# Up-projection moved ahead of the small-value selection, with new phase order, pool sizes and a PSUM scratch tile in the feed-forward plan

A Trainium2 kernel in Tile, reviewed for correctness before it was run.

## The reference

~~~python
import numpy as np
import jax
import jax.numpy as jnp
def _softmax(x, axis=-1):
    return jax.nn.softmax(x, axis=axis)
def _gelu(x):
    return jax.nn.gelu(x, approximate=True)
def _silu(x):
    return jax.nn.silu(x)
def _sigmoid(x):
    return jax.nn.sigmoid(x)
def _layernorm(x, axis=-1, eps=1e-05):
    m = jnp.mean(x, axis=axis, keepdims=True)
    v = jnp.var(x, axis=axis, keepdims=True)
    return (x - m) / jnp.sqrt(v + eps)
def _scatter_add(tgt, idx, src, axis=0):
    return tgt.at[idx].add(src)
def _segment_sum(src, seg, n):
    return jax.ops.segment_sum(src, seg, n)
kernel_name = 'mk_perceiver_d1_seqx_r4_887c45'
def setup_inputs(seed: int=0):
    np.random.seed(seed)
    _w = jnp.asarray
    def _rec_inputs():
        import jax
        import jax.numpy as jnp
        _rk = jax.random.key(seed)
        x = -0.0003929 + 0.9999 * jax.random.normal(jax.random.fold_in(_rk, 1), (16, 64, 1024), jnp.float32)
        _lenS = 64 - jax.random.randint(jax.random.fold_in(_rk, 7), (16,), 0, max(1, 64 // 4) + 1, jnp.int32)
        _lenS2 = 1601 - jax.random.randint(jax.random.fold_in(_rk, 8), (16,), 0, max(1, 1601 // 4) + 1, jnp.int32)
        _ctx_1024P = jax.random.normal(jax.random.fold_in(_rk, 11), (16, 16, 256), jnp.float32)
        _ctx_1024c = jax.random.dirichlet(jax.random.fold_in(_rk, 511), 0.3 * jnp.ones((16,), jnp.float32), (16, 1601))
        _ctx_1024t = jnp.einsum('bsk,bkd->bsd', _ctx_1024c, _ctx_1024P)
        _ctx_1024t = _ctx_1024t * jax.lax.rsqrt(jnp.mean(jnp.square(_ctx_1024t)) + 1e-12) * 0.953939
        ctx_1024 = -1.39393e-06 + 0.999914 * (_ctx_1024t + 0.3 * jax.random.normal(jax.random.fold_in(_rk, 611), (16, 1601, 256), jnp.float32))
        _validS = jnp.arange(64)[None, :] < _lenS[:, None]
        _validS2 = jnp.arange(1601)[None, :] < _lenS2[:, None]
        _causal = jnp.tril(jnp.ones((64, 64), dtype=bool))
        mask_SxS2_ff0 = jnp.where(jnp.ones((64, 1601), dtype=bool), 0.0, -1000000000.0).astype(jnp.float32)
        return (x, ctx_1024, mask_SxS2_ff0)
    x, ctx_1024, mask_SxS2_ff0 = _rec_inputs()
    def _L0_xattn_setup():
        import math
        import jax, jax.numpy as jnp
        import numpy as np
        N_HEADS = 32
        N_KV_HEADS = 8
        N_REP = N_HEADS // N_KV_HEADS
        HEAD_DIM = 1024 // N_HEADS
        key = jax.random.key(seed)
        kq, kk, kv = jax.random.split(key, 3)
        B, S, T = (2, 512, 512)
        q = jax.random.normal(kq, (B, S, N_HEADS * HEAD_DIM), dtype=jnp.float32)
        k = jax.random.normal(kk, (B, T, N_KV_HEADS * HEAD_DIM), dtype=jnp.float32)
        v = jax.random.normal(kv, (B, T, N_KV_HEADS * HEAD_DIM), dtype=jnp.float32)
        mask = jnp.zeros((S, T), dtype=jnp.float32)
        return {'q': q, 'k': k, 'v': v, 'start_pos': 0, 'mask': mask}
    _L0_xattn_all = _L0_xattn_setup()
    _L0_xattn_in = {k: v for k, v in _L0_xattn_all.items() if k in ()}
    del _L0_xattn_all
    def _L0_attn_setup():
        import jax, jax.numpy as jnp
        import numpy as np
        K_FACTOR = 0.5
        key = jax.random.key(seed)
        k1, k2, k3, k4 = jax.random.split(key, 4)
        B, S, H, I = (1, 512, 1024, 2752)
        x = jax.random.normal(k1, (B, S, H), dtype=jnp.float32)
        w_gate = jax.random.normal(k2, (I, H), dtype=jnp.float32) * 0.02
        w_up = jax.random.normal(k3, (I, H), dtype=jnp.float32) * 0.02
        w_down = jax.random.normal(k4, (H, I), dtype=jnp.float32) * 0.02
        return {'x': x, 'w_gate': w_gate, 'w_up': w_up, 'w_down': w_down}
    _L0_attn_all = _L0_attn_setup()
    _L0_attn_in = {k: v for k, v in _L0_attn_all.items() if k in ('w_gate', 'w_up', 'w_down')}
    del _L0_attn_all
    def _L0_ffn_setup():
        import jax, jax.numpy as jnp
        import numpy as np
        B_, S, D = (4, 1024, 1024)
        E, R, O = (8, 16, 1024)
        TOP_K = 2
        SCALING = 8.0 / R
        key = jax.random.key(seed)
        ks = jax.random.split(key, 5)
        x = jax.random.normal(ks[0], (B_, S, D), dtype=jnp.float32)
        router_w = jax.random.normal(ks[1], (E, D), dtype=jnp.float32) * (1.0 / np.sqrt(D))
        router_b = jax.random.normal(ks[2], (E,), dtype=jnp.float32) * 0.01
        A = jax.random.normal(ks[3], (E, R, D), dtype=jnp.float32) * (1.0 / np.sqrt(D))
        Bm = jax.random.normal(ks[4], (E, O, R), dtype=jnp.float32) * 0.02
        return {'x': x, 'router_w': router_w, 'router_b': router_b, 'A': A, 'Bm': Bm}
    _L0_ffn_all = _L0_ffn_setup()
    _L0_ffn_in = {k: v for k, v in _L0_ffn_all.items() if k in ('router_w', 'router_b', 'A', 'Bm')}
    del _L0_ffn_all
    return {'x': x, 'ctx_1024': ctx_1024, 'mask_SxS2_ff0': mask_SxS2_ff0, 'L0_attn_w_gate': _L0_attn_in['w_gate'], 'L0_attn_w_up': _L0_attn_in['w_up'], 'L0_attn_w_down': _L0_attn_in['w_down'], 'L0_ffn_router_w': _L0_ffn_in['router_w'], 'L0_ffn_router_b': _L0_ffn_in['router_b'], 'L0_ffn_A': _L0_ffn_in['A'], 'L0_ffn_Bm': _L0_ffn_in['Bm']}
def reference(x, ctx_1024, mask_SxS2_ff0, L0_attn_w_gate, L0_attn_w_up, L0_attn_w_down, L0_ffn_router_w, L0_ffn_router_b, L0_ffn_A, L0_ffn_Bm):
    import jax
    import jax.numpy as jnp
    def _L0_xattn_ref(q, k, v, start_pos, mask):
        import math
        import jax, jax.numpy as jnp
        import numpy as np
        N_HEADS = 32
        N_KV_HEADS = 8
        N_REP = N_HEADS // N_KV_HEADS
        HEAD_DIM = 1024 // N_HEADS
        b, s, _ = q.shape
        t = k.shape[1]
        xq = q.reshape(b, s, N_KV_HEADS, N_REP, HEAD_DIM)
        xk = k.reshape(b, t, N_KV_HEADS, HEAD_DIM)
        xv = v.reshape(b, t, N_KV_HEADS, HEAD_DIM)
        scores = jnp.einsum('bsgrd,btgd->bgrst', xq, xk) / math.sqrt(HEAD_DIM)
        scores = scores + mask
        probs = jax.nn.softmax(scores.astype(jnp.float32), axis=-1).astype(q.dtype)
        out = jnp.einsum('bgrst,btgd->bsgrd', probs, xv)
        return out.reshape(b, s, N_HEADS * HEAD_DIM)
    def _L0_attn_ref(x, w_gate, w_up, w_down):
        import jax, jax.numpy as jnp
        import numpy as np
        K_FACTOR = 0.5
        s = jax.nn.silu(jnp.einsum('bsh,ih->bsi', x, w_gate))
        B, S, I = s.shape
        k = int(K_FACTOR * I)
        _, idx = jax.lax.top_k(-jnp.abs(s), k)
        flat = s.reshape(B * S, I)
        rows = jnp.arange(B * S)[:, None]
        flat = flat.at[rows, idx.reshape(B * S, k)].set(0.0)
        s = flat.reshape(B, S, I)
        s = s * jnp.einsum('bsh,ih->bsi', x, w_up)
        return jnp.einsum('bsi,hi->bsh', s, w_down)
    def _L0_ffn_ref(x, router_w, router_b, A, Bm):
        import jax, jax.numpy as jnp
        import numpy as np
        B_, S, D = (4, 1024, 1024)
        E, R, O = (8, 16, 1024)
        TOP_K = 2
        SCALING = 8.0 / R
        flat = x.reshape(-1, x.shape[-1])
        N = flat.shape[0]
        logits = flat @ router_w.T + router_b
        probs = jax.nn.softmax(logits, axis=-1)
        topv, topi = jax.lax.top_k(probs, TOP_K)
        gates = topv / jnp.sum(topv, axis=-1, keepdims=True)
        w = jnp.zeros((N, E), dtype=flat.dtype).at[jnp.arange(N)[:, None], topi].add(gates)
        h = jnp.einsum('nd,erd->ner', flat, A)
        hw = h * w[:, :, None]
        out = jnp.einsum('ner,eor->no', hw, Bm) * SCALING
        return out.reshape(*x.shape[:-1], O)
    x = x + _L0_xattn_ref(_layernorm(x, axis=-1), ctx_1024, ctx_1024, 0, mask_SxS2_ff0)
    x = x + _L0_attn_ref(_layernorm(x, axis=-1), L0_attn_w_gate, L0_attn_w_up, L0_attn_w_down)
    x = x + _L0_ffn_ref(_layernorm(x, axis=-1), L0_ffn_router_w, L0_ffn_router_b, L0_ffn_A, L0_ffn_Bm)
    return x
_drawn_inputs = setup_inputs
def setup_inputs(seed=0):
    import zlib
    import numpy as np
    out = dict(_drawn_inputs(seed))
    spreads = {'mask_SxS2_ff0': (0.0, 0.8)}
    factors = {'L0_ffn_router_w': 2.84, 'L0_ffn_router_b': 8.0}
    for name, (base, spread) in spreads.items():
        noise = np.random.default_rng([zlib.crc32(name.encode()), seed]).standard_normal(out[name].shape)
        drawn = base * np.exp(spread * noise) if base else spread * noise
        out[name] = jnp.asarray(drawn.astype(out[name].dtype))
    for name, factor in factors.items():
        out[name] = (out[name] * factor).astype(out[name].dtype)
    return out
~~~

## The kernel before

This version passed the check below.

Parts that the change does not touch are left out, as marked.

~~~python
import math
from contextlib import ExitStack
import concourse.bass as bass
import concourse.tile as tile
from concourse import mybir
from concourse.masks import make_identity
from concourse._compat import with_exitstack
F32 = mybir.dt.float32
I32 = mybir.dt.int32
BF16 = mybir.dt.bfloat16
I16 = mybir.dt.int16
U8 = mybir.dt.uint8
AF = mybir.ActivationFunctionType
ALU = mybir.AluOpType
AX = mybir.AxisListType
PSUM = bass.MemoryType.PSUM
P = 128
B, S, D = 16, 64, 1024
T, C = 1601, 256
HD = 32
NT = B * S // P
NTC = (T + P - 1) // P
TL = T - (NTC - 1) * P
PARTS = [(0, 289), (289, 801), (801, 1089), (1089, T)]
NCH = len(PARTS)
I = 2752
IC = 344
NIC = I // IC
NH = D // P
NIB = (I + P - 1) // P
NCC = NIC // 2
NB = NIB // 2
PARTS_D = [(0, 3), (3, 6), (6, 9), (9, NB)]
HC = D // 2
WC = 3 * HC
GW, DW = NCC * (NH // 2) * IC, NB * HC
NU = 16
assert I % 2 == 0
K_ZERO = I // 2
E, R = 8, 16
SCALING = 8.0 / R
EPS = 1e-5
LOWEST = -3.0e38
# ... lines 44 to 58 left out
):
    nc = tc.nc
    const = ctx.enter_context(tc.tile_pool(name="const", bufs=1))
    dram = ctx.enter_context(
        tc.tile_pool(name="dram", bufs=1, space=bass.MemoryType.DRAM)
    )
    small = ctx.enter_context(tc.tile_pool(name="small", bufs=4))
    ident = const.tile([P, P], F32, name="ident")
    make_identity(nc, ident)
    neg_half = const.tile([P, 1], F32, name="neg_half")
# ... lines 69 to 79 left out
    class Norm:
        def __init__(self, xt, name):
            self.xt, self.name = xt, name
            self.st = small.tile([P, 2, 6], F32, tag="st", name=f"st_{name}")
        def half(self, j):
            dve.bn_stats(self.st[:, j, :], self.xt[:, j * 512 : (j + 1) * 512])
        def end(self):
            name = self.name
            mv = small.tile([P, 2], F32, tag="mv", name=f"mv_{name}")
            dve.bn_aggr(mv, self.st)
            ve = small.tile([P, 1], F32, tag="ve", name=f"ve_{name}")
            dve.tensor_scalar(ve, mv[:, 1:2], EPS, None, ALU.add)
            rstd = small.tile([P, 1], F32, tag="rstd", name=f"rstd_{name}")
            pool.tensor_tensor(rstd, ve, neg_half, ALU.pow)
            self.mean, self.rstd = mv[:, 0:1], rstd
    early, late = ExitStack(), ExitStack()
    def new_pool(stack, name, bufs, side="left", space=bass.MemoryType.SB):
        return stack.enter_context(
            tc.tile_pool(name=name, bufs=bufs, side=side, space=space, reuse_waits="tile")
        )
    ps_o = new_pool(ctx, "ps_o", 1, "left", PSUM)
    ffn = ctx.enter_context(ExitStack())
    a1 = new_pool(early, "a1", 1)
    ktp = new_pool(early, "kT", 3)
    qtp = new_pool(early, "qT", 2)
    scp = new_pool(early, "sc", 2)
    xnp = new_pool(late, "xn", 1, "right")
    vp = new_pool(late, "v", 3, "right")
    ptp = new_pool(late, "pT", 8, "right")
    otp = new_pool(late, "oT", 2, "right")
    twp = new_pool(early, "tw", 3)
    xp = new_pool(late, "x", 3, "right")
    ps_s = new_pool(early, "ps_s", 1, "left", PSUM)
    ps_t = new_pool(early, "ps_t", 4, "right", PSUM)
    xs = [dram.tile([P, D], F32, tag=f"xs{i}", name=f"xs{i}") for i in range(NT)]
    ts = [
        dram.tile([4, P, w.shape[2]], F32, tag=f"ts{k}", name=f"ts{k}")
# ... lines 117 to 124 left out
    def sums_in(u):
        (w, _), n = sum_columns(u)
        sums[u] = twp.tile([P, 4, DW // NU], F32, tag="tw", name=f"tw{u}")[:, :, :n]
# ... lines 128 to 137 left out
    def load_x(i, parts=1):
        x[i] = xp.tile([P, D], F32, tag="x", name=f"x{i}")
# ... lines 140 to 142 left out
    mask2 = a1.tile([P, T], F32, name="mask2")
    qT, kv, oT, rs_tok = {}, {}, {}, {}
    def load_kv(b):
        kT = [ktp.tile([P, T], F32, tag="kT", name=f"kT{b}_{h}") for h in range(2)]
        v = [vp.tile([P, NTC, P], F32, tag="v", name=f"v{b}_{h}") for h in range(2)]
        full = (NTC - 1) * P
        for h in range(2):
            rows = ctx_t[b, h * P : (h + 1) * P]
            if b == h == 0:
                for t0, t1 in PARTS:
                    cols = slice(t0, t1)
                    sp_queue.dma_start(kT[h][:, cols], rows[:, cols])
                    for half in range(2):
                        sp_queue.dma_start(
                            mask2[half * S : (half + 1) * S, cols], mask[:, cols]
                        )
            else:
                sp_queue.dma_start(kT[h], rows)
        for h in range(2):
# ... lines 162 to 167 left out
    def scaled_rows(i, norm, engine):
        xn = xnp.tile([P, 2, 4, 4, HD], F32, tag="xn", name=f"xn{i}")
# ... lines 170 to 175 left out
    def turn_queries(i, xn, h):
        if h == 0:
            qT[i] = qtp.tile([P, 2, 2, 4, S], F32, tag="qt", name=f"qt{i}")
        pt = ps_t.tile([P, 4, P], F32, tag="pt", name=f"ptq{i}_{h}")
# ... lines 180 to 186 left out
    class Group:
# ... lines 188 to 191 left out
        def scores(self, c, spare=False):
            b, h, rh = self.b, self.h, self.rh
            if c == 0:
                self.sc = [
                    scp.tile([P, T], F32, tag=f"sc{g}", name=f"sc{g}_{self.name}")
                    for g in range(4)
                ]
                self.mx = small.tile([P, 4, NCH], F32, tag="mx", name=f"mx_{self.name}")
                self.sums = small.tile([P, 4], F32, tag="sums", name=f"sums_{self.name}")
# ... lines 201 to 203 left out
            homes = [[(ps_s, f"ps{g}"), (ps_t, "pt")] for g in range(3)]
            homes.append([(ps_t, "pt"), (ps_o, "po")])
            self.ps = []
            for g in range(4):
                home, tag = homes[g][spare]
                ps = home.tile([P, 512], F32, tag=tag, name=f"ps{g}_{self.name}_{c}")
                self.ps.append(ps)
            for g in range(4):
                rows = slice(g * HD, (g + 1) * HD)
# ... lines 213 to 220 left out
        def masked(self, c, heads=range(4)):
# ... lines 222 to 233 left out
            if c == NCH - 1 and 2 in heads:
                self.nm = small.tile([P, 4], F32, tag="nm", name=f"nm_{self.name}")
# ... lines 236 to 241 left out
        def turn(self, heads):
            copies, rest = [], None
            for g in heads:
                self.pT[g] = ptp.tile([P, NTC, P], F32, tag="pT", name=f"pT{g}_{self.name}")
            parts = [(g, q, q + 4) for g in heads for q in range(0, NTC - 1, 4)]
            for g, c0, c1 in parts + [(g, NTC - 1, NTC) for g in heads]:
# ... lines 248 to 250 left out
                else:
                    pt = ps_t.tile([P, 4, P], F32, tag="pt", name=f"pt{g}_{self.name}_{c0}")
# ... lines 253 to 255 left out
                for c in range(c0, c1):
                    pe.transpose(
                        pt[:w, k + c - c0, :], self.sc[g][:, c * P : c * P + w], ident
                    )
                copies.append(
                    (self.pT[g][:w, c0:c1, :], pt[:w, k : k + c1 - c0, :])
                )
            return copies
        def values(self, c0, c1):
            if c0 == 0:
                self.po = ps_o.tile([P, 512], F32, tag="po", name=f"po_{self.name}")
                self.po = self.po[:, :P]
            po, v = self.po, kv[self.b][1][self.h]
            for c in range(c0, c1):
                w = min(P, T - c * P)
                for g in range(4):
                    pe.matmul(
                        po[g * HD : (g + 1) * HD, :],
                        v[:w, c, g * HD : (g + 1) * HD],
                        self.pT[g][:w, c, :],
# ... lines 276 to 278 left out
        def keep(self):
            i, bb = self.b // 2, self.b % 2
            if bb == 0 and self.h == 0 and self.rh == 0:
                oT[i] = otp.tile([P, 2, 4, 2, S], F32, tag="oT", name=f"oT{i}")
                rs_tok[i] = small.tile([P, 2, 4, 4], F32, tag="rs", name=f"rs{i}")
            act.copy(
                oT[i][:, self.h, 2 * self.rh : 2 * self.rh + 2, bb, :],
                self.po.rearrange("p (r s) -> p r s", r=2),
            )
            for rl in range(2):
# ... lines 289 to 293 left out
    def finish_tile(i, h, home=ps_t, tag="pt"):
        if h == 0:
            att[i] = xnp.tile([P, 2, 4, 4, HD], F32, tag="xn", name=f"att{i}")
        rows = att[i][:, h]
        pt = home.tile([P, 4, P], F32, tag=tag, name=f"pto{i}_{h}")
# ... lines 299 to 319 left out
    warm = ps_t.tile([P, 4, P], F32, tag="pt", name="warm")
# ... lines 321 to 333 left out
    for n in range(ng):
# ... lines 335 to 341 left out
        if n == ng - 3:
            for j in range(2):
                x[j] = xp.tile([P, D], F32, tag="x", name=f"x{j}_f")
                sp_queue.dma_start(x[j], xs[j])
        for d in range(2):
            add = None
            long = (groups[n + 1], 2 * d + 1) if n + 1 < ng and n + d > 0 else None
            short = (groups[n + 1 + d], 2 - 2 * d) if n + 1 + d < ng else None
            if long:
                long[0].scores(long[1])
# ... lines 352 to 356 left out
            copies = group.turn((2 * d, 2 * d + 1))
            on_act = 3 if last else 5
            for copy in copies[:on_act]:
                act.copy(*copy)
# ... lines 361 to 384 left out
            if i < NT:
                if (m, d) == (4, 0):
                    norm = Norm(x[i], f"q{i}")
                if (m, d) in ((4, 0), (5, 0)):
                    norm.half(m - 4)
                if (m, d) == (5, 1):
                    norm.end()
                    xn = scaled_rows(i, norm, pool)
            if last:
                xn = first[d].tile([P, D], F32, tag=("xn", "oT")[d], name=f"xn_f{d}")
                norm = Norm(x[d], f"f{d}")
                norm.half(0)
                norm.half(1)
                norm.end()
                dve.tensor_scalar(xn, x[d], norm.mean, norm.rstd, ALU.subtract, ALU.mult)
                first_xn[d] = xn
    early.close()
    ring = new_pool(ffn, "ring", 5)
    hsp = new_pool(ffn, "hS", 3)
    sp = {0: new_pool(ffn, "s0", 2)}
    ps_g = new_pool(ffn, "ps_g", 5, "left", PSUM)
    ps_x = new_pool(ffn, "ps_x", 2, "right", PSUM)
    tmu, tmv = new_pool(ffn, "tmu", 2), new_pool(ffn, "tmv", 3)
    selp = mp = rp = sump = xdp = ra_sb = bm_sb = rb_sb = None
    def attention_over():
        nonlocal selp, mp, rp, sump, xdp, ra_sb, bm_sb, rb_sb
        late.close()
        sp[1] = new_pool(ffn, "s1", 4)
        sump = new_pool(ffn, "S1", 1)
        xdp = new_pool(ffn, "xd", 1)
        selp = new_pool(ffn, "sel", 1)
        mw = new_pool(ffn, "moe_w", 1)
        mp = new_pool(ffn, "moe", 1)
        rp = new_pool(ffn, "route", 2)
        ra_sb = mw.tile([P, NH, E + E * R], F32, name="ra_sb")
        nc.scalar.dma_start(ra_sb, ra)
        bm_sb = mw.tile([E * R, D], F32, name="bm_sb")
        nc.scalar.dma_start(bm_sb, bm)
        rb_sb = mw.tile([P, E], F32, name="rb_sb")
        nc.scalar.dma_start(rb_sb, router_b.to_broadcast([P, E]))
    def px_tile(shape, name):
        return ps_x.tile(shape, F32, tag="px", name=name)
    plan = Plan({"pg": 5, "px": 2, "u": 2, "v": 3, "opening": 1})
    add = plan.add
    s, hS, hs, a = {}, {}, {}, {}
    A11, A12, A22, S1, S2, S3, S4 = range(7)
    A21 = S3
    PRODUCTS = {
        1: (A11, (0, 0)), 2: (A12, (0, 2)), 3: (S4, (0, 3)), 4: (A22, (1, 2)),
        5: (S1, (1, 1)), 6: (S2, (1, 3)), 7: (S3, (1, 0)),
    }
    ORDER = [6, 1, 2, 5, 7, 3, 4]
    def weight_part(k, quarter, c0, c1, name):
        w = ring.tile([P, WC], F32, tag="w", name=name)[:, : c1 - c0]
        summed, q = quarter
        home = ts[k] if summed else (wg, wu, wd)[k]
        nc.sync.dma_start(w, home[q, :, c0:c1])
        return w
    def quad_turned(src, dst, rank, name, after):
        box, px = {}, plan.hold("px")
        def turn():
# ... lines 446 to 449 left out
        def copy():
            act.copy(dst(), box["pt"])
        t = add("PE", 0.55, turn, after, rank, takes=px)
        return add("ACT", 0.55, copy, [t], 0, frees=px)
    def normed(rows, xn, rank, name, after, margin=0.0):
        box = {}
        def stats():
            st = small.tile([P, 2, 6], F32, tag="st", name=f"st_{name}")
            for j in range(2):
                dve.bn_stats(st[:, j, :], rows()[:, j * 512 : (j + 1) * 512])
            mv = small.tile([P, 2], F32, tag="mv", name=f"mv_{name}")
            dve.bn_aggr(mv, st)
            ve = small.tile([P, 1], F32, tag="ve", name=f"ve_{name}")
            dve.tensor_scalar(ve, mv[:, 1:2], EPS, None, ALU.add)
            box.update(mv=mv, ve=ve)
        def power():
            rstd = small.tile([P, 1], F32, tag="rstd", name=f"rstd_{name}")
            pool.tensor_tensor(rstd, box["ve"], neg_half, ALU.pow)
            box["rstd"] = rstd
        def scale():
            dve.tensor_scalar(
                xn(), rows(), box["mv"][:, 0:1], box["rstd"], ALU.subtract, ALU.mult
            )
        t = add("DVE", 1.75, stats, after, rank, margin=margin)
        t = add("POOL", 0.6, power, [t], rank)
        return add("DVE", 0.85, scale, [t], rank)
    def widen(k, n, pair, rank, name, first, gated):
        i1, i2 = pair
        done = {i: [None] * NIC for i in pair}
        for c in range(NCC):
            box = {}
            banks = {p: plan.hold("pg") for p in ORDER}
            held_u, opening = plan.hold("u"), plan.hold("opening")
            def unit(p, c=c, box=box):
# ... lines 484 to 487 left out
                pg = ps_g.tile([P, HC], F32, tag="pg", name=f"pg_{name}_{c}_{p}")
                box[p] = pg[:, :IC]
                for j in range(NH // 2):
                    pe.matmul(
                        box[p], hS[n][:, factor, j, :], w[:, j * IC : (j + 1) * IC],
                        start=(j == 0), stop=(j == NH // 2 - 1),
                    )
            def home(i, half, c=c):
                return s[i][:, (half * NCC + c) * IC : (half * NCC + c + 1) * IC]
            def summed(dst, q0, q1, box=box, c=c, home=home):
                if dst == "u":
                    box[dst] = tmu.tile([P, HC], F32, tag="u", name=f"u_{name}_{c}")[:, :IC]
                elif dst not in box and not gated:
                    box[dst] = home(*dst)
                elif dst not in box:
                    box[dst] = tmv.tile([P, IC], F32, tag="v", name=f"v_{name}_{c}_{dst}")
                if q1:
                    dve.tensor_tensor(box[dst], box[q0], box[q1], ALU.add)
                else:
                    act.copy(box[dst], box[q0])
            def end(dst, box=box, home=home):
                rows = home(*dst)
                if gated:
                    pool.tensor_tensor(rows, rows, box[dst], ALU.mult)
                else:
                    act.activation(rows, rows, AF.Silu)
            def sum_task(args, deps, frees=(), takes=None, engine="DVE", f=summed):
                return add(
                    engine, 0.44, lambda: f(*args), deps, 0, takes=takes, frees=frees
                )
            def ended(dst, dep, frees=None, c=c, f=end):
                i, half = dst
                done[i][half * NCC + c] = add(
                    "POOL" if gated else "ACT", 0.9 if gated else 0.44, lambda: f(dst),
                    [dep] + ([gated[i][c]] if gated else []), 0, frees=frees,
                )
            t = {}
            for j, p in enumerate(ORDER):
                t[p] = add(
                    "PE", 2.32, lambda p=p, f=unit: f(p),
                    first(p) + ([t[ORDER[j - 1]]] if j else []), rank,
                    takes=(banks[p], None if j else opening),
                    frees=opening if p == 7 else None,
                )
            c11, c12, c21, c22 = (i1, 0), (i1, 1), (i2, 0), (i2, 1)
            held = {q: plan.hold("v") if gated else None for q in (c11, c12, c21, c22)}
            t["p1"] = sum_task((c11, 1, None), [t[1]], banks[1], held[c11], "ACT")
            t["u"] = sum_task(("u", 6, c11), [t["p1"], t[6]], banks[6], held_u)
            t["11"] = sum_task((c11, 2, c11), [t["u"], t[2]], banks[2])
            ended(c11, t["11"], held[c11])
            t["12"] = sum_task((c12, 5, "u"), [t["u"], t[5]], (), held[c12])
            t["21"] = sum_task(
# ... lines 540 to 548 left out
    def gate(pair, n, rank, after):
        i1, i2 = pair
        engine, name, cost = (dve, "DVE", 0.62) if n == 0 else (pool, "POOL", 1.25)
        turned = []
        for i in pair:
            def start(i=i):
                s[i] = sp[i % 6 > 1].tile([P, NIB * P], F32, tag="s", name=f"s{i}")
                if i == i1:
                    hS[n] = hsp.tile([P, 7, NH // 2, P], F32, tag="hS", name=f"hS{n}")
                pool.memset(s[i][:, I:], 0.0)
                if i not in first_xn:
                    nc.sync.dma_start(s[i][:, D : 2 * D], xs[i])
            t = add("POOL", 0.1, start, after(i), rank)
            if i not in first_xn:
                t = normed(
                    lambda i=i: s[i][:, D : 2 * D], lambda i=i: s[i][:, :D], min(rank, 2),
                    f"f{i}", [t], 3.0,
                )
            for half, q in enumerate((A11, A12) if i == i1 else (A21, A22)):
                turned.append(
                    quad_turned(
                        lambda i=i, half=half: first_xn.get(i, s[i])[
                            :, half * HC : (half + 1) * HC
                        ],
                        lambda q=q: hS[n][:, q], rank, f"f{i}_{half}", [t],
                    )
                )
        def summed(dst, q0, q1, op):
            return lambda: engine.tensor_tensor(
                *(hS[n][:, q].rearrange("p k t -> p (k t)") for q in (dst, q0, q1)), op
            )
        hs[n] = turned
        t11, t12, t21, t22 = turned
        t1 = add(name, cost, summed(S1, A21, A22, ALU.add), [t21, t22], rank)
        t2 = add(name, cost, summed(S2, S1, A11, ALU.subtract), [t1, t11], rank)
        t3 = add(name, cost, summed(S3, A11, A21, ALU.subtract), [t1, t11], rank)
        t4 = add(name, cost, summed(S4, A12, S2, ALU.subtract), [t2, t12], rank)
        ready = {1: t11, 2: t12, 3: t4, 4: t22, 5: t1, 6: t2, 7: t3}
        return widen(0, n, pair, rank, f"g{n}", lambda p: [ready[p]] + (p == 6) * [t1, t3], None)
    def drop_small(pair, n, gated, after):
        box = {}
        def magnitudes():
            for j, i in enumerate(pair):
                a[j] = selp.tile([P, I], F32, tag=f"a{j}", name=f"a{i}")
                rank = selp.tile([P, I], I16, tag=f"rank{j}", name=f"rank{n}_{j}")
                box[f"rank{j}"], box[f"keep{j}"] = rank, rank.bitcast(BF16)
                dve.tensor_scalar(
                    a[j].bitcast(I32), s[i][:, :I].bitcast(I32), 0x7FFFFFFF, None,
                    ALU.bitwise_and,
                )
            box["junk0"] = selp.tile([P, I], U8, tag="junk0", name=f"junk{n}")
            box["junk1"] = box["rank1"].bitcast(U8)[:, :I]
            cand = small.tile([P, 2], I32, tag="cand", name=f"cand{n}")
            dve.memset(cand, 1 << 30)
            box["cand"] = cand
            box["over"] = small.tile([P, 2], F32, tag="over", name=f"over{n}")
        t = add("DVE", 3.4, magnitudes, gated[pair[0]] + gated[pair[1]] + after, 1)
        for bit in range(30, -1, -1):
            def below():
                dve.tensor_scalar(
                    box["junk0"], a[0], box["cand"][:, 0:1].bitcast(F32),
                    float(-K_ZERO), ALU.is_lt, ALU.add,
                    accum_out=box["over"][:, 0:1],
                )
            def signs():
                act.activation(
                    box["junk1"], a[1], AF.Sign, bias=box["cand"][:, 1:2].bitcast(F32),
                    scale=-1.0, accum_out=box["over"][:, 1:2],
                )
            def settle(bit=bit):
                gone = small.tile([P, 2], I32, tag="gone", name=f"gone{n}_{bit}")
                dve.tensor_scalar(
                    gone, box["over"], 0.0, float(1 << bit), ALU.is_ge, ALU.mult
                )
                cand = small.tile([P, 2], I32, tag="cand", name=f"cand{n}_{bit}")
                dve.scalar_tensor_tensor(
                    cand, box["cand"], (1 << bit) >> 1, gone,
                    ALU.bitwise_or, ALU.bitwise_xor,
                )
                box["cand"] = cand
                box["over"] = small.tile([P, 2], F32, tag="over", name=f"over{n}_{bit}")
            t0 = add("DVE", 3.15, below, [t], 3)
            t1 = add("ACT", 2.8, signs, [t], 3)
            t = add("DVE", 0.35, settle, [t0, t1], 1)
        def one_short():
            short = small.tile([P, 1], F32, tag="short", name=f"short{n}")
            thr1 = box["cand"][:, 1:2]
            dve.tensor_scalar(
# ... lines 637 to 639 left out
            step = small.tile([P, 1], I32, tag="step", name=f"step{n}")
            dve.tensor_scalar(step, short, 0.0, None, ALU.is_lt)
            dve.tensor_tensor(thr1, thr1, step, ALU.add)
        t = add("DVE", 3.5, one_short, [t], 2)
        kept = {}
        for j, i in enumerate(pair):
            def balance(j=j):
                b = small.tile([P, 1], F32, tag="bal", name=f"bal{n}_{j}")
# ... lines 648 to 652 left out
            def ranks(j=j):
                thr = box["cand"][:, j : j + 1].bitcast(F32)
                eq = box["junk0"]
                dve.tensor_scalar(eq, a[j], thr, None, ALU.is_equal)
                dve.tensor_tensor_scan(box[f"rank{j}"], eq, eq, 0.0, ALU.add, ALU.max)
            def keep(j=j):
                rank, eq = box[f"rank{j}"], box["junk0"]
                thr = box["cand"][:, j : j + 1].bitcast(F32)
                ties = small.tile([P, 1], F32, tag="ties", name=f"ties{n}_{j}")
# ... lines 662 to 665 left out
                dve.scalar_tensor_tensor(
                    box[f"keep{j}"], a[j], thr, eq, ALU.is_gt, ALU.add
                )
            if j == 0:
                tb = [add("ACT", 2.8, lambda j=j, f=balance: f(j), [t], 2) for j in range(2)]
            t = add("DVE", 7.6, ranks, [t] + tb[j:], 2)
            t = add("DVE", 6.4, keep, [t, tb[j]], 2)
            kept[i] = []
            for c in range(NCC):
                def zero(c=c, i=i, j=j):
                    rows, keep = (
                        q[:, :I].rearrange("p (h c) -> p h c", h=2)[
                            :, :, c * IC : (c + 1) * IC
                        ]
                        for q in (s[i], box[f"keep{j}"])
                    )
                    pool.tensor_tensor(rows, rows, keep, ALU.mult)
                kept[i].append(add("POOL", 1.8, zero, [t], 0))
        return kept, t
    def turned(pair, rank, upped):
        done = {i: [] for i in pair}
        for q in range(0, NIB, 4):
            n = min(4, NIB - q)
            chunks = range(q * P // IC, min(NIC - 1, ((q + n) * P - 1) // IC) + 1)
            for i in pair:
                box, px = {}, plan.hold("px")
                def turn(q=q, n=n, i=i, box=box):
                    pt = px_tile([P, 4, P], f"ptd_{i}_{q}")
                    for c in range(q, q + n):
                        pe.transpose(
                            pt[:, c - q, :], s[i][:, c * P : (c + 1) * P], ident
                        )
                    box["pt"] = pt
                def copy(q=q, n=n, i=i, box=box):
                    act.copy(
# ... lines 701 to 703 left out
                t = add(
                    "PE", 0.12 * n + 0.1, turn, [upped[i][c] for c in chunks], rank, takes=px
                )
                done[i] += [add("ACT", 0.52, copy, [t], 0, frees=px)] * n
        return done
    def down(pair, n, rank, turns):
        i1, i2 = pair
        box = {}
        banks = {p: plan.hold("pg") for p in PRODUCTS}
        held_u, opening = plan.hold("u"), plan.hold("opening")
        def rows(quarter, j):
# ... lines 715 to 721 left out
            return s[i][:, (half * NB + b0) * P : (half * NB + b1) * P]
        def turned(i, half, j):
            b0, b1 = PARTS_D[j]
            return turns[i][half * NB + b0 : half * NB + b1]
        def summed(j, dst, q0, q1, op):
            if dst == S1 and "S1" not in box:
                box["S1"] = sump.tile([P, NB * P], F32, tag="S1", name=f"S1_{n}")
            pool.tensor_tensor(rows(dst, j), rows(q0, j), rows(q1, j), op)
        def unit(p, j):
            quarter, weight = PRODUCTS[p]
            b0, b1 = PARTS_D[j]
            if j == 0:
                box[p] = ps_g.tile([P, HC], F32, tag="pg", name=f"pd_{n}_{p}")
            if p == 1 and j == 0:
                for i in pair:
                    x[i] = xdp.tile([P, D], F32, tag=f"x{i % 2}", name=f"xd{i}")
                    nc.sync.dma_start(x[i], xs[i])
            w = weight_part(2, weight, b0 * HC, b1 * HC, f"w_d{n}_{p}_{j}")
            for b in range(b0, b1):
# ... lines 741 to 744 left out
                )
        def task(engine, cost, f, args, deps, rank=0, **kw):
            return add(engine, cost, lambda: f(*args), deps, rank, **kw)
        def sum_tasks(dst, q0, q1, op, deps):
            return [
                task("POOL", 1.0, summed, (j, dst, q0, q1, op), deps(j), rank)
                for j in range(len(PARTS_D))
            ]
        def start_u():
            box["u"] = tmu.tile([P, HC], F32, tag="u", name=f"u_d{n}")
# ... lines 755 to 760 left out
        sums = {
            5: sum_tasks(
                S1, A21, A22, ALU.add, lambda j: turned(i2, 0, j) + turned(i2, 1, j)
            )
        }
        sums[7] = sum_tasks(
            S3, A11, A21, ALU.subtract, lambda j: [sums[5][j]] + turned(i1, 0, j)
        )
        t, parts = {}, []
        def product(p, ready):
            t[p] = []
            for j, (b0, b1) in enumerate(PARTS_D):
                deps = ready(j) + parts[-1:]
                t[p].append(
                    task(
                        "PE", 0.865 * (b1 - b0), unit, (p, j), deps, rank,
                        takes=() if j else (banks[p], opening if p == 1 else None),
                        frees=opening if (p, j) == (6, 0) else None,
                    )
                )
                parts.append(t[p][-1])
        product(1, lambda j: turned(i1, 0, j))
        sums[6] = sum_tasks(
            S2, S1, A11, ALU.subtract, lambda j: [t[1][j], sums[5][j], sums[7][j]]
# ... lines 785 to 787 left out
        product(6, lambda j: [sums[6][j]])
        product(2, lambda j: turned(i1, 1, j))
        sums[3] = sum_tasks(
            S4, A12, S2, ALU.subtract, lambda j: [t[2][j], t[6][j], sums[6][j]]
        )
        product(3, lambda j: [sums[3][j]])
        product(4, lambda j: turned(i2, 1, j))
        rows_of = {11: (i1, 0), 12: (i1, 1), 21: (i2, 0), 22: (i2, 1)}
        ends = {}
        def added(q, what, frees=(), engine="DVE"):
            deps = ([ends[q]] if q in ends else []) + t[what][-1:]
            ends[q] = task(
                engine, 0.6 if engine == "DVE" else 1.25, to_x,
                (*rows_of[q], what, dve if engine == "DVE" else pool), deps, frees=frees,
            )
        added(11, 1)
# ... lines 804 to 806 left out
        added(21, 7, banks[7])
        t["p1"] = task("ACT", 0.52, start_u, (), t[1] + [ends[11]], frees=banks[1], takes=held_u)
        t["u"] = [task("DVE", 0.6, end_u, (), t[6] + [t["p1"]], frees=banks[6])]
        for q in (12, 21, 22):
            added(q, "u", held_u if q == 22 else (), "POOL")
        added(11, 2, banks[2])
        added(12, 3, banks[3])
        added(21, 4, banks[4])
        return {i1: [ends[11], ends[12]], i2: [ends[22], ends[21]]}
    def experts(i, after):
        box = {}
        def row(name, width=E):
            return rp.tile([P, width], F32, tag=name, name=f"{name}_{i}")
# ... lines 820 to 827 left out
        def logits():
            pl = px_tile([P, E + E * R], f"pl{i}")
            for k in range(NH):
                pe.matmul(
                    pl, h3T()[:, k, :], ra_sb[:, k, :],
                    start=(k == 0), stop=(k == NH - 1),
                )
            box["pl"] = pl
        def biased():
            lg, nm = row("lg"), row("nm", 1)
            dve.tensor_tensor(lg, box["pl"][:, :E], rb_sb, ALU.add)
            dve.tensor_reduce(nm, lg, AX.X, ALU.max, negate=True)
            box.update(lg=lg, nm=nm)
# ... lines 841 to 853 left out
        def weigh():
            wt = row("wt")
            dve.tensor_tensor(wt, box["p"], box["sel"], ALU.mult)
            hw = mp.tile([P, E, R], F32, tag="hw", name=f"hw{i}")
# ... lines 858 to 864 left out
        def normaliser():
            den, rden, norm = row("den", 1), row("rden", 1), row("norm", 1)
            dve.tensor_reduce(den, box["wt"], AX.X, ALU.add)
            dve.reciprocal(rden, den)
            dve.tensor_scalar(norm, rden, SCALING, None, ALU.mult)
            box["norm"] = norm
        def turn():
# ... lines 872 to 874 left out
        def copy():
            hwT = mp.tile([E * R, P], F32, tag="hwT", name=f"hwT{i}")
            act.copy(hwT, box["ph"])
            box["hwT"] = hwT
        t = normed(lambda: x[i], lambda: s[i][:, :D], 1, f"m{i}", after)
        copies, pl, ph = [], plan.hold("px"), plan.hold("px")
        for g in range(2):
            copies.append(
                quad_turned(
                    lambda g=g: s[i][:, g * HC : (g + 1) * HC],
# ... lines 885 to 890 left out
        t = add("DVE", 2.1, choose, [tb], 1)
        t = add("DVE", 0.5, weigh, [te, t], 1, frees=pl)
        add("DVE", 0.6, normaliser, [t], 1)
        t = add("PE", 0.2, turn, [t], 0, takes=ph)
        t = add("ACT", 0.3, copy, [t], 0, frees=ph)
        done = []
        for j in range(2):
            cols = slice(j * 512, (j + 1) * 512)
            py = plan.hold("px")
            def back(j=j, cols=cols):
                py = px_tile([P, 512], f"py{i}_{j}")
                pe.matmul(py, box["hwT"], bm_sb[:, cols], start=True, stop=True)
                box["py", j] = py
            def result(j=j, cols=cols):
                dve.scalar_tensor_tensor(
                    s[i][:, cols], box["py", j], box["norm"], x[i][:, cols],
                    ALU.mult, ALU.add,
                )
                nc.sync.dma_start(out[i * P : (i + 1) * P, cols], s[i][:, cols])
            tb = add("PE", 0.9, back, [t], 0, takes=py)
            done.append(add("DVE", 0.7, result, [tb], 0, frees=py))
        return done
    pairs = [(i, i + 1) for i in range(0, NT, 2)]
    order = ["g0", "g1", "g2", "u0", "d0", "u1", "g3", "d1", "u2", "d2", "u3", "d3"]
    rank = {name: 10 + 10 * j for j, name in enumerate(order)}
    gated = [gate(pairs[0], 0, rank["g0"], lambda i: [])]
    t = add("PE", 2.9, lambda: groups[-1].values(0, NTC), [], rank["g0"] - 5)
    t = add("ACT", 0.3, lambda: groups[-1].keep(), [t], 0)
    def end():
        for h in range(2):
            copy, add = finish_tile(NT - 1, h, ps_x, "px")
            act.copy(*copy)
            add()
        nc.sync.dma_start(xs[NT - 1], x[NT - 1])
        attention_over()
    over = add("PE", 1.1, end, [t] + hs[0], rank["g0"] - 5)
    gated += [gate(pairs[n], n, rank[f"g{n}"], lambda i: [over]) for n in (1, 2)]
    ends, chosen = {}, []
    for n, pair in enumerate(pairs):
        kept, t = drop_small(pair, n, gated[n], chosen)
        chosen = [t]
        upped = widen(
            1, n, pair, rank[f"u{n}"], f"u{n}",
            lambda p, kept=kept, i=pair[0]: kept[i][:1], kept,
        )
        turns = turned(pair, rank[f"u{n}"] - 1, upped)
        downed = down(pair, n, rank[f"d{n}"], turns)
        for i in pair:
            ends[i] = experts(i, downed[i])
        if n == 0:
            gated.append(
                gate(pairs[3], 3, rank["g3"], lambda i: ends[i - 6])
            )
    plan.run()
class Plan:
    class Hold:
        def __init__(self, kind):
            self.kind, self.freed_by = kind, None
    class Task:
        def __init__(self, engine, cost, emit, deps, rank, takes, margin):
            self.engine, self.cost, self.emit = engine, cost, emit
            self.deps, self.rank, self.takes, self.margin = list(deps), rank, takes, margin
            self.end = None
    def __init__(self, buffers):
        self.buffers, self.tasks = buffers, []
        self.hold = self.Hold
    def add(self, engine, cost, emit, deps, rank, takes=None, frees=None, margin=0.0):
        holds, frees = (
            [hold for hold in (h if isinstance(h, tuple) else (h,)) if hold]
            for h in (takes, frees)
        )
        task = self.Task(engine, cost, emit, deps, rank, holds, margin)
        for hold in frees:
            hold.freed_by = task
        self.tasks.append(task)
        return task
    def run(self):
        hop = 0.1
        waiting = {e: [] for e in ("PE", "DVE", "ACT", "POOL")}
        for n, task in enumerate(self.tasks):
            task.key = (task.rank, n)
            waiting[task.engine].append(task)
        for tasks in waiting.values():
            tasks.sort(key=lambda task: task.key)
# ... lines 975 to 977 left out
        def done(task, engine):
            hops = hop * (task.engine != engine)
            return task.end is not None and task.end + hops <= now + 1e-9
        def free_of(hold):
            held, count = taken[hold.kind], self.buffers[hold.kind]
            return len(held) < count or done(held[-count].freed_by, "")
        while left:
            started = False
            for engine, tasks in waiting.items():
                if free[engine] > now:
                    continue
                for task in tasks:
                    if not all(done(d, engine) for d in task.deps):
                        continue
                    if task.margin and any(d.end + task.margin > now for d in task.deps):
                        continue
                    if not all(free_of(hold) for hold in task.takes):
                        continue
                    for hold in task.takes:
                        taken[hold.kind].append(hold)
                    task.emit()
                    task.end = free[engine] = now + task.cost
# ... lines 1000 to 1003 left out
            if not started:
                later = [t for t in free.values() if t > now + 1e-9]
                now = min(later + [now + hop]) if later else now + hop
def kernel(
    x,
# ... lines 1009 to 1017 left out
):
# ... lines 1019 to 1027 left out
    def wide(w):
        w = np.asarray(w).reshape(2, NCC, IC, 2, NH // 2, P)
        return w.transpose(3, 0, 5, 1, 4, 2).reshape(4, P, GW)
    laid_out = {
# ... lines 1032 to 1044 left out
    for name, a in laid_out.items():
# ... lines 1046 to 1048 left out
        args.append(nc.dram_tensor(f"in_{name}_dram", a.shape, dt, kind="ExternalInput").ap())
    args.append(nc.dram_tensor("out_0_dram", (B * S, D), F32, kind="ExternalOutput").ap())
# ... lines 1051 to 1055 left out
~~~

## The change

The up-projection of a pair no longer waits for the threshold search. It starts once the magnitudes are copied, multiplies into the gated rows, and the keep mask is applied to the product afterwards, so TensorE has work while VectorE searches. The phase order becomes g0, u0, g1, d0, u1, g2 and so on, so two transposed-activation tiles should be enough and the freed SBUF pays for a sixth weight buffer. The search's `gone` bits move to the idle PSUM bank of the attention output.

~~~diff
--- before.py
+++ after.py
@@ -398,25 +398,26 @@
                 norm.end()
                 dve.tensor_scalar(xn, x[d], norm.mean, norm.rstd, ALU.subtract, ALU.mult)
                 first_xn[d] = xn
     early.close()
-    ring = new_pool(ffn, "ring", 5)
-    hsp = new_pool(ffn, "hS", 3)
+    ring = new_pool(ffn, "ring", 6)
+    hsp = new_pool(ffn, "hS", 2)
     sp = {0: new_pool(ffn, "s0", 2)}
     ps_g = new_pool(ffn, "ps_g", 5, "left", PSUM)
     ps_x = new_pool(ffn, "ps_x", 2, "right", PSUM)
     tmu, tmv = new_pool(ffn, "tmu", 2), new_pool(ffn, "tmv", 3)
-    selp = mp = rp = sump = xdp = ra_sb = bm_sb = rb_sb = None
+    selp = mp = rp = sump = xdp = ra_sb = bm_sb = rb_sb = marks = None
     def attention_over():
-        nonlocal selp, mp, rp, sump, xdp, ra_sb, bm_sb, rb_sb
+        nonlocal selp, mp, rp, sump, xdp, ra_sb, bm_sb, rb_sb, marks
         late.close()
         sp[1] = new_pool(ffn, "s1", 4)
         sump = new_pool(ffn, "S1", 1)
         xdp = new_pool(ffn, "xd", 1)
         selp = new_pool(ffn, "sel", 1)
         mw = new_pool(ffn, "moe_w", 1)
         mp = new_pool(ffn, "moe", 1)
         rp = new_pool(ffn, "route", 2)
+        marks = ps_o.tile([P, 512], F32, tag="po", name="marks").bitcast(I32)
         ra_sb = mw.tile([P, NH, E + E * R], F32, name="ra_sb")
         nc.scalar.dma_start(ra_sb, ra)
         bm_sb = mw.tile([E * R, D], F32, name="bm_sb")
         nc.scalar.dma_start(bm_sb, bm)
@@ -518,9 +519,9 @@
             def ended(dst, dep, frees=None, c=c, f=end):
                 i, half = dst
                 done[i][half * NCC + c] = add(
                     "POOL" if gated else "ACT", 0.9 if gated else 0.44, lambda: f(dst),
-                    [dep] + ([gated[i][c]] if gated else []), 0, frees=frees,
+                    [dep] + (gated or []), 0, frees=frees,
                 )
             t = {}
             for j, p in enumerate(ORDER):
                 t[p] = add(
@@ -584,9 +585,9 @@
         t3 = add(name, cost, summed(S3, A11, A21, ALU.subtract), [t1, t11], rank)
         t4 = add(name, cost, summed(S4, A12, S2, ALU.subtract), [t2, t12], rank)
         ready = {1: t11, 2: t12, 3: t4, 4: t22, 5: t1, 6: t2, 7: t3}
         return widen(0, n, pair, rank, f"g{n}", lambda p: [ready[p]] + (p == 6) * [t1, t3], None)
-    def drop_small(pair, n, gated, after):
+    def drop_small(pair, n, gated, after, up):
         box = {}
         def magnitudes():
             for j, i in enumerate(pair):
                 a[j] = selp.tile([P, I], F32, tag=f"a{j}", name=f"a{i}")
@@ -602,8 +603,9 @@
             dve.memset(cand, 1 << 30)
             box["cand"] = cand
             box["over"] = small.tile([P, 2], F32, tag="over", name=f"over{n}")
         t = add("DVE", 3.4, magnitudes, gated[pair[0]] + gated[pair[1]] + after, 1)
+        upped = up([t])
         for bit in range(30, -1, -1):
             def below():
                 dve.tensor_scalar(
                     box["junk0"], a[0], box["cand"][:, 0:1].bitcast(F32),
@@ -615,9 +617,9 @@
                     box["junk1"], a[1], AF.Sign, bias=box["cand"][:, 1:2].bitcast(F32),
                     scale=-1.0, accum_out=box["over"][:, 1:2],
                 )
             def settle(bit=bit):
-                gone = small.tile([P, 2], I32, tag="gone", name=f"gone{n}_{bit}")
+                gone = marks[:, 2 * bit : 2 * bit + 2]
                 dve.tensor_scalar(
                     gone, box["over"], 0.0, float(1 << bit), ALU.is_ge, ALU.mult
                 )
                 cand = small.tile([P, 2], I32, tag="cand", name=f"cand{n}_{bit}")
@@ -679,9 +681,11 @@
                         ]
                         for q in (s[i], box[f"keep{j}"])
                     )
                     pool.tensor_tensor(rows, rows, keep, ALU.mult)
-                kept[i].append(add("POOL", 1.8, zero, [t], 0))
+                deps = [t, upped[i][c], upped[i][NCC + c]]
+                kept[i].append(add("POOL", 1.8, zero, deps, 0))
+            kept[i] = kept[i] * 2
         return kept, t
     def turned(pair, rank, upped):
         done = {i: [] for i in pair}
         for q in range(0, NIB, 4):
@@ -910,9 +914,9 @@
             tb = add("PE", 0.9, back, [t], 0, takes=py)
             done.append(add("DVE", 0.7, result, [tb], 0, frees=py))
         return done
     pairs = [(i, i + 1) for i in range(0, NT, 2)]
-    order = ["g0", "g1", "g2", "u0", "d0", "u1", "g3", "d1", "u2", "d2", "u3", "d3"]
+    order = ["g0", "u0", "g1", "d0", "u1", "g2", "d1", "u2", "g3", "d2", "u3", "d3"]
     rank = {name: 10 + 10 * j for j, name in enumerate(order)}
     gated = [gate(pairs[0], 0, rank["g0"], lambda i: [])]
     t = add("PE", 2.9, lambda: groups[-1].values(0, NTC), [], rank["g0"] - 5)
     t = add("ACT", 0.3, lambda: groups[-1].keep(), [t], 0)
@@ -926,15 +930,14 @@
     over = add("PE", 1.1, end, [t] + hs[0], rank["g0"] - 5)
     gated += [gate(pairs[n], n, rank[f"g{n}"], lambda i: [over]) for n in (1, 2)]
     ends, chosen = {}, []
     for n, pair in enumerate(pairs):
-        kept, t = drop_small(pair, n, gated[n], chosen)
+        kept, t = drop_small(
+            pair, n, gated[n], chosen,
+            lambda t: widen(1, n, pair, rank[f"u{n}"], f"u{n}", lambda p: t, t),
+        )
         chosen = [t]
-        upped = widen(
-            1, n, pair, rank[f"u{n}"], f"u{n}",
-            lambda p, kept=kept, i=pair[0]: kept[i][:1], kept,
-        )
-        turns = turned(pair, rank[f"u{n}"] - 1, upped)
+        turns = turned(pair, rank[f"d{n}"] - 1, kept)
         downed = down(pair, n, rank[f"d{n}"], turns)
         for i in pair:
             ends[i] = experts(i, downed[i])
         if n == 0:
~~~

## The check

The check is the build for the chip, then a run in the instruction-level simulator with its race detector on. The run must end, and the outputs must be finite and agree with the reference within bounds. The ways it can end:

A. it passes
B. a data race: two accesses to the same memory (SBUF, PSUM or DRAM) that nothing orders, a PSUM bank conflict among them
C. a semaphore race: a wait that different increments can meet, or an increment or clear that is not ordered with a wait and can change what the wait sees
D. deadlock or hang: instructions wait on each other for ever, whether the build finds the cycle, the simulator stops, or the run times out
E. NaN or inf turns up in an output or on the way
F. wrong values: finite, but they differ from the reference by more than the check allows
G. a read of memory that was never written or still holds another tile's data, or an access out of bounds
H. the build refuses the kernel: no space, an operand or instruction that the hardware rules do not allow, or a check of the builder such as low-precision accumulation
I. the chip stops the program with an error

## The review, before the run

**Activation tiles `hS` (greatest risk).** `hsp` drops from 3 slots to 2. `hS[n]` is written by the ACT copies of `quad_turned` and by the S1–S4 sums. It is read by 28 gate products and, later, by 28 up products. `hS[2]` can take a slot only after u0's last product has read `hS[0]`; `hS[1]` lives until u1.

Nothing in `Plan` knows this. Its buffers are `{"pg": 5, "px": 2, "u": 2, "v": 3, "opening": 1}`. Gate 2 depends only on `over`: `gate(pairs[n], n, rank[f"g{n}"], lambda i: [over]) for n in (1, 2)`. Rank 60 is only a preference, because `run()` emits any ready task on a free engine.

Count from the end of g0's last PE product, t=0.
- The norms of tiles 2–5 fit on DVE inside g0's 65 us. Five banks keep PE busy throughout g0, so the quads of g1 and g2 are all still waiting at t=0.
- The final sum and Silu end near 1.1. `magnitudes` (3.4) ends near 4.6, so u0 cannot start before about 4.7.
- PE emits g1's four quads by about 2.8, limited by two `px` banks. g1's first product needs three POOL sums of 1.25 each and is ready only after about 7.
- PE is therefore free at about 3.0, and g2's quads are ready. Two or three go out, with the first ACT copy into `hS[2]` near 3.7. All of this is emitted before u0's first product.

The emitted order is then:
- ACT: the copy into `hS[2]` waits for the release of `hS[0]`.
- PE: g2's third quad waits for a `px` bank which that copy must free.
- PE: u0's products, which would release `hS[0]`, come after that quad.
- ACT: u0's `p1` copies, which free `pg` banks, come after the blocked copy.

If the engines keep the emitted order, this is a closed cycle. The definitions of `pe`, `act` and `sp_queue` are not shown. Their use beside bare `nc.scalar.dma_start` and `nc.sync.dma_start` suggests ordered wrappers. If the scheduler may move u0 past the blocked work, the cycle opens, since u0 needs no `px`.

The pattern repeats. g3 waits for `ends[i - 6]`, not for u1, yet `hS[3]` needs the slot of `hS[1]`. Any PE pause in u1 lets g3's quads out early.

**Selection buffers.** `selp` has one slot per tag. `zero` of a pair now also waits for `upped`, while the next pair's `signs` writes the new `rank1` tile. `chosen` covers `keep` but not `zero`. u0 (65 us) should finish inside a selection of about 150 us. u1 follows d0 and has far less slack, so the same kind of cycle is possible there.

**`marks`.** It is the one `po` slot, allocated in `attention_over()` after `keep()` of the last group has been emitted. Columns 0–61 of 512 are used. The writes are int32, and `scalar_tensor_tensor` takes one PSUM input (`gone`) and one SBUF input. That satisfies the Trainium skill's "PSUM — Partial Sum Buffer", which allows one PSUM tensor input per VectorE instruction and requires 4-byte writes. Only DVE touches this bank after `keep()`. Banks total 1+5+2=8. Safe.

**Order on `s`.** `ended` waits on `[dep] + (gated or [])`, where `gated` is the `magnitudes` task, so |s| is copied before the in-place multiply. `zero` waits for both halves, `upped[i][c]` and `upped[i][NCC + c]`. Safe.

**Indices.** `zero` for chunk c covers both halves, and `kept[i] * 2` has length 8 and maps chunk c to task c mod 4. That matches `turned`. Safe.

**Numerics.** (s·up)·keep equals (s·keep)·up for a 0/1 mask. The search uses only `a`. Safe.

**Space.** `hS` frees 14336 bytes per partition and the sixth ring slot takes 6144. Safe.

**Closures.** `lambda p: t, t` is called at once, and `[t]` is captured before `t` is rebound. Safe.

**Least trust.** `hsp = new_pool(ffn, "hS", 2)`, with no matching hold in `Plan`.

Chances: A 0.20, B 0.01, C 0.01, D 0.70, E 0.01, F 0.03, G 0.02, H 0.01, I 0.01

Forecast: D.

## The result

The version deadlocked.

~~~text
DeadlockException: Deadlock detected!
Tile hS2_14097 (needed by I-14437, InstTensorCopy from kernel.py::76) is waiting for a slot of tag 'hS' of pool 'hS' (bufs=2); all of that tag's slots are held by hS0_14004, hS1_14089.
Tile pt_f5_0_14439 (needed by I-14440, InstMatmult from kernel.py::76) is waiting for a slot of tag 'px' of pool 'ps_x' (bufs=2); all of that tag's slots are held by pt_f4_0_14426, pt_f4_1_14431.
Tile w_u0_0_4_14518 (needed by I-14519, InstDMACopy from kernel.py::442) is waiting for a slot of tag 'w' of pool 'ring' (bufs=6); all of that tag's slots are held by w_u0_0_1_14455, w_u0_0_2_14470, w_u0_0_3_14510, w_u0_0_5_14486, w_u0_0_6_14447, w_u0_0_7_14496.
Tile s6_15834 (needed by I-15837, InstDMACopy from kernel.py::561) is waiting for a slot of tag 's' of pool 's0' (bufs=2); all of that tag's slots are held by s0_14003, s1_14006.
Tile xd2_16378 (needed by I-16379, InstDMACopy from kernel.py::742) is waiting for a slot of tag 'x0' of pool 'xd' (bufs=1); all of that tag's slots are held by xd0_15306.
Tile xd3_16380 (needed by I-16381, InstDMACopy from kernel.py::742) is waiting for a slot of tag 'x1' of pool 'xd' (bufs=1); all of that tag's slots are held by xd1_15308.
If the tiles on a line above must be live at the same time, raise bufs= for their tag or give some of them another tag.
  line 1054, in kernel: with tile.TileContext(nc) as tc:
~~~

## The repair

A later version passed the same check. Against the failing version:

~~~diff
--- before.py
+++ after.py
@@ -419,21 +419,21 @@
         marks = ps_o.tile([P, 512], F32, tag="po", name="marks").bitcast(I32)
         ra_sb = mw.tile([P, NH, E + E * R], F32, name="ra_sb")
         nc.scalar.dma_start(ra_sb, ra)
         bm_sb = mw.tile([E * R, D], F32, name="bm_sb")
         nc.scalar.dma_start(bm_sb, bm)
         rb_sb = mw.tile([P, E], F32, name="rb_sb")
         nc.scalar.dma_start(rb_sb, router_b.to_broadcast([P, E]))
     def px_tile(shape, name):
         return ps_x.tile(shape, F32, tag="px", name=name)
-    plan = Plan({"pg": 5, "px": 2, "u": 2, "v": 3, "opening": 1})
+    plan = Plan({"pg": 5, "px": 2, "u": 2, "v": 3, "hS": 2, "opening": 1})
     add = plan.add
-    s, hS, hs, a = {}, {}, {}, {}
+    s, hS, held_h, hs, a = {}, {}, {}, {}, {}
     A11, A12, A22, S1, S2, S3, S4 = range(7)
     A21 = S3
     PRODUCTS = {
         1: (A11, (0, 0)), 2: (A12, (0, 2)), 3: (S4, (0, 3)), 4: (A22, (1, 2)),
         5: (S1, (1, 1)), 6: (S2, (1, 3)), 7: (S3, (1, 0)),
     }
     ORDER = [6, 1, 2, 5, 7, 3, 4]
     def weight_part(k, quarter, c0, c1, name):
         w = ring.tile([P, WC], F32, tag="w", name=name)[:, : c1 - c0]
@@ -522,19 +522,22 @@
                     "POOL" if gated else "ACT", 0.9 if gated else 0.44, lambda: f(dst),
                     [dep] + (gated or []), 0, frees=frees,
                 )
             t = {}
             for j, p in enumerate(ORDER):
                 t[p] = add(
                     "PE", 2.32, lambda p=p, f=unit: f(p),
                     first(p) + ([t[ORDER[j - 1]]] if j else []), rank,
                     takes=(banks[p], None if j else opening),
-                    frees=opening if p == 7 else None,
+                    frees=(
+                        opening if p == 7 else None,
+                        held_h[n] if (k, c, p) == (1, NCC - 1, 4) else None,
+                    ),
                 )
             c11, c12, c21, c22 = (i1, 0), (i1, 1), (i2, 0), (i2, 1)
             held = {q: plan.hold("v") if gated else None for q in (c11, c12, c21, c22)}
             t["p1"] = sum_task((c11, 1, None), [t[1]], banks[1], held[c11], "ACT")
             t["u"] = sum_task(("u", 6, c11), [t["p1"], t[6]], banks[6], held_u)
             t["11"] = sum_task((c11, 2, c11), [t["u"], t[2]], banks[2])
             ended(c11, t["11"], held[c11])
             t["12"] = sum_task((c12, 5, "u"), [t["u"], t[5]], (), held[c12])
             t["21"] = sum_task(
@@ -553,19 +556,27 @@
         turned = []
         for i in pair:
             def start(i=i):
                 s[i] = sp[i % 6 > 1].tile([P, NIB * P], F32, tag="s", name=f"s{i}")
                 if i == i1:
                     hS[n] = hsp.tile([P, 7, NH // 2, P], F32, tag="hS", name=f"hS{n}")
                 pool.memset(s[i][:, I:], 0.0)
                 if i not in first_xn:
                     nc.sync.dma_start(s[i][:, D : 2 * D], xs[i])
-            t = add("POOL", 0.1, start, after(i), rank)
+            if i == i1:
+                held_h[n] = plan.hold("hS")
+            t = add(
+                "POOL", 0.1, start, after(i), rank,
+                takes=held_h[n] if i == i1 else None,
+            )
+            if i == i2:
+                t.deps.append(began)
+            began = t
             if i not in first_xn:
                 t = normed(
                     lambda i=i: s[i][:, D : 2 * D], lambda i=i: s[i][:, :D], min(rank, 2),
                     f"f{i}", [t], 3.0,
                 )
             for half, q in enumerate((A11, A12) if i == i1 else (A21, A22)):
                 turned.append(
                     quad_turned(
                         lambda i=i, half=half: first_xn.get(i, s[i])[
~~~

## Which parts matter

Each of these was run through the same check:

- only the part of the repair at lines 428 to 430 (from `plan = Plan({"pg": 5, "px": 2, "u": 2, "v": 3, "opening": 1})`) of the failing version: deadlocked, as before

## Why

**The fault.** The change takes a slot from the activation tiles with `hsp = new_pool(ffn, "hS", 2)`, but nothing in `Plan` accounts for those slots. Its buffers stay `{"pg": 5, "px": 2, "u": 2, "v": 3, "opening": 1}`.

With three slots, `hS[0]`, `hS[1]` and `hS[2]` could live together. Gate 3 waited for `ends[i - 6]`, which comes after u0's last read of `hS[0]`. With two slots, `hS[2]` cannot be written until u0's last product has read `hS[0]`. Gate 2 still waits only for `over`: `gate(pairs[n], n, rank[f"g{n}"], lambda i: [over]) for n in (1, 2)`. The new `order` puts g2 after u0 only by rank, and `run()` starts any ready task on a free engine. u0's products wait for the `magnitudes` task through `up([t])`, so g2's quads can be ready first.

**The emitted order.** The numbers in the message rise in this order:
- `pt_f4_0_14426` and `pt_f4_1_14431`, the two quads of tile 4, take both `px` slots.
- `I-14437`, an `InstTensorCopy`, is the first write of `hS2`. In the code that is an `act.copy` of `quad_turned`.
- `pt_f5_0_14439`, with its transpose `I-14440`, is g2's third quad.
- `w_u0_0_6_14447`, the weight of u0's first product (ORDER begins with 6), comes after these.

**The cycle.** The ACT copy is the waiter. Its slot is held by `hS0` and `hS1`, both earlier in the code. `hS0` is released only after u0's products, which are later in the code. On PE those products stand behind `I-14440`. `I-14440` waits for a `px` slot, and the blocked ACT copies are what free one. No wait in this loop can end.

The `ring` line agrees. All six slots are held by u0's weights 6, 1, 2, 5, 7 and 3, the first six of ORDER, and the seventh waits. So the weight of u0's first product was never released. The waits of `s6`, `xd2` and `xd3` come later in the code and read as consequences.

**The repair.** It adds `"hS": 2` to the plan and creates `held_h[n] = plan.hold("hS")`. The `start` task of each pair's first tile takes that hold. The task with `(k, c, p) == (1, NCC - 1, 4)`, the last product of the pair's up-projection, frees it. The third hold is then granted only when the first one's freeing task is done. g2's `start`, and with it every g2 quad, is therefore emitted after u0's last product. The same rule makes g3 wait for u1.

The lines `t.deps.append(began)` and `began = t` keep the second tile's `start` behind the first's. Without them, the second tile's quads could be emitted before `hS[n]` exists (not run).

This is a cure. The pool keeps two slots and the emission order itself changes.

The run with only lines 428 to 430 deadlocked as before. Declaring the buffer and the dictionary does nothing until a task takes and frees the hold. The taking, the freeing and the `began` edge were not run apart. The repair leaves `marks`, the changed `zero` dependencies, `ring` at 6 and the new `order` alone, so none of them is the fault in the repaired order.

**Not settled.** The code of `pe` and `act` is left out. That they keep emitted order is inferred from the message: u0's first product lists no slot it lacks, yet never releases its weight. Whether g3 would have deadlocked on `hS[1]`, or whether a return to three slots would pass, was not run.

## On a chip

The build refuses the kernel, so no program reaches the chip. A program with the same order and slot waits would hang: "Debugging Trainium Hangs" in the Trainium skill names an unsatisfiable set of dependencies or semaphore waits as a cause of kernel hangs. That it would be these waits rests on the code and the tool message; no chip run is shown.

## The review in hindsight

The forecast was right, and so was the mechanism. The deciding step was to see that "Nothing in `Plan` knows this" and that rank is only a preference. The timing then showed g2's quads ready before `magnitudes` let u0 start. The message matches point by point: an ACT copy blocked on `hS2`, g2's third quad (`pt_f5_0`) blocked on `px`, and u0's first weight numbered after both.

The review left one condition open, "If the engines keep the emitted order", because the wrappers are left out. The `ring` line later supported it.

One suspicion was not borne out by what was run. Of the selection buffers the review said "the same kind of cycle is possible there". The message has no line for pool `sel`, and the repair passes with those buffers and the `chosen` dependency unchanged.

## What to carry to other kernels

When a pool loses a slot and phases are reordered to make that fit, check that every new user of the slot waits, by a dependency or a counted hold, for the last reader of the tile it replaces. A priority rank gives no such guarantee, because a list scheduler such as `run()` may start a later phase as soon as it is ready and its engine is free. Declaring a buffer count is not enough either: a task must take the hold before the first write, and the last reader must free it.
